# A change to a kernel

A Trainium2 kernel in raw Bass. Each change is traced through the code before it is run; then its result is given, and at the end why.

## The inputs

From the reference program:

~~~python
kernel_name = 'mk_conv_seq_d4_conv_nhwc256_c668d7'
~~~

The reference program's inputs, by name, type and shape:

~~~text
x: float32 [2, 64, 64, 256]
L0_conv_ln1_w: float32 [256]
L0_conv_ln1_b: float32 [256]
L0_conv_qkv_w: float32 [768, 256]
L0_conv_qkv_b: float32 [768]
L0_conv_proj_w: float32 [256, 256]
L0_conv_proj_b: float32 [256]
L0_conv_ln2_w: float32 [256]
L0_conv_ln2_b: float32 [256]
L0_conv_fc1_w: float32 [1024, 256]
L0_conv_fc1_b: float32 [1024]
L0_conv_fc2_w: float32 [256, 1024]
L0_conv_fc2_b: float32 [256]
L1_conv_w1: float32 [2, 8, 32, 32]
L1_conv_b1: float32 [2, 8, 32]
L1_conv_w2: float32 [2, 8, 32, 32]
L1_conv_b2: float32 [2, 8, 32]
L2_conv_qkv_w: float32 [256, 768]
L2_conv_qkv_b: float32 [768]
L2_conv_proj_w: float32 [256, 256]
L2_conv_proj_b: float32 [256]
L2_conv_n1_w: float32 [256]
L2_conv_n1_b: float32 [256]
L2_conv_n2_w: float32 [256]
L2_conv_n2_b: float32 [256]
L2_conv_mlp_w1: float32 [256, 512]
L2_conv_mlp_b1: float32 [512]
L2_conv_mlp_w2: float32 [512, 256]
L2_conv_mlp_b2: float32 [256]
L3_conv_gn_scale: float32 [256]
L3_conv_gn_bias: float32 [256]
L3_conv_w_qkv: float32 [256, 768]
L3_conv_w_out: float32 [256, 256]
L3_conv_b_out: float32 [256]
~~~

## The kernel

This version passes the check below. Parts that the changes do not touch are left out, as marked.

~~~python
import math
from contextlib import ExitStack
import numpy as np
import concourse.bass as bass
from concourse import mybir
F32 = mybir.dt.float32
F16 = mybir.dt.float16
BF16 = mybir.dt.bfloat16
ALU = mybir.AluOpType
ACT = mybir.ActivationFunctionType
AX = mybir.AxisListType
P = 128
B, H, W, C = 2, 64, 64, 256
T = B * H * W
GT = 512
# ... lines 16 to 18 left out
PR, PC = 8, 16
LN_EPS = 1e-5
OPERAND_SCALE = 16.0
PROB_SCALE = 1024.0
FREE = 1
class Phase:
# ... lines 25 to 32 left out
        for sem in self.used:
# ... lines 34 to 36 left out
    def sb(self, name, shape, dt=F32):
        return self.stack.enter_context(self.nc.sbuf_tensor(f"{self.name}_{name}", shape, dt))
    def ps(self, name, shape, dt=F32):
        return self.stack.enter_context(self.nc.psum_tensor(f"{self.name}_{name}", shape, dt))
    def sem(self, name):
        self.used.append(self.stack.enter_context(self.nc.semaphore(f"{self.name}_{name}")))
        return self.used[-1]
    def sems(self, name, n):
        return [self.sem(f"{name}{k}") for k in range(n)]
# ... lines 46 to 50 left out
class Chain:
    def __init__(self, eng, sem, start=0):
        self.eng, self.sem, self.start, self.n = eng, sem, start, 0
    def step(self, ins):
        ins.then_inc(self.sem, 1)
        self.n += 1
    def settle(self):
        self.eng.wait_ge(self.sem, self.start + self.n)
    def link(self, ins):
        self.step(ins)
        self.settle()
def row(ap):
    return ap.rearrange("(o n) -> o n", o=1).broadcast_to([P, ap.shape[0]])
def front_phase(nc, name, kind, x, ident, w_qkv, b_qk, b_v, gamma, beta, qk_out, v_out, heads,
                q_patches, group_affine=None, xn_out=None):
    hd = C // heads
    vw = 2 * hd + 1
    V_UNITS, QK_UNITS = 2, 4
    UNITS = V_UNITS + QK_UNITS
    with Phase(nc, name) as ph:
        idt = ph.sb("ident", [P, P])
# ... lines 72 to 95 left out
        consts = ph.sem("consts")
        bias_ready = ph.sem("bias_ready")
# ... lines 98 to 117 left out
        block = ph.block()
# ... lines 119 to 125 left out
        def _(sp):
# ... lines 127 to 148 left out
            for dst, src in loads:
                sp.dma_start(dst, src).then_inc(weights_in, 16)
# ... lines 151 to 163 left out
        def _(pool):
            pool.sem_inc(qk_lo, FREE)
            pool.memset(eps[:, :], LN_EPS).then_inc(consts, 1)
            for u in range(2):
                v = vs[u][:, :, :].rearrange("p t (h f) -> p (t h) f", f=vw)
                pool.memset(v[:, :, hd:hd + 1], OPERAND_SCALE).then_inc(consts, 1)
            with pool.Fori(0, GROUPS // 2) as i:
                for u in range(2):
                    g = 2 * i + u
                    for m in range(QK_UNITS):
                        pool.wait_ge(qk_hi, QK_UNITS * g + m + 1)
                        pool.tensor_tensor(qks[u][:, m, 1, :], lin[:, m, :], qks[u][:, m, 0, :],
                                           ALU.subtract).then_inc(qk_lo, 1)
        @block.tensor
        def _(pe):
# ... lines 179 to 204 left out
        def _(act):
            act.sem_inc(xt_ready, FREE)
            for u in range(2):
                act.sem_inc(qk_stored[u], FREE)
            act.wait_ge(weights_in, 16 * len(loads))
            act.wait_ge(consts, 3)
            if b_qk is not None:
                act.mul(qkb[:, :], qkb[:, :], OPERAND_SCALE).then_inc(bias_ready, 1)
                act.mul(vb[:, :], vb[:, :], OPERAND_SCALE).then_inc(bias_ready, 1)
                act.wait_ge(bias_ready, 2)
            with act.Fori(0, GROUPS // 2) as i:
                for u in range(2):
                    g = 2 * i + u
                    if kind == "layer":
                        act.wait_ge(var_ready, g + 1)
                        act.activation(std[:, :], mv[:, :, 1], ACT.Sqrt, bias=eps[:, :]).then_inc(std_ready, 1)
                    if kind == "arsinh":
                        steps = Chain(act, act_steps, 2 * g)
# ... lines 223 to 225 left out
                        act.activation(root[:, :, :], root[:, :, :], ACT.Sqrt, bias=1.0).then_inc(root_ready, 1)
# ... lines 227 to 229 left out
                    for c in range(CH):
# ... lines 231 to 233 left out
                        else:
                            ins = act.activation(xT[:, c, :], tp[c][:, :], ACT.Identity,
                                                 bias=bcol[:, c:c + 1], scale=gcol[:, c:c + 1])
# ... lines 237 to 239 left out
                    for m in range(QK_UNITS):
                        act.wait_ge(mm_ready, UNITS * g + V_UNITS + m + 1)
                        bank = mm[V_UNITS + m]
                        bias = qkb[:, m:m + 1] if b_qk is not None else 0.0
# ... lines 244 to 248 left out
                        act.activation(high, src, ACT.Identity, bias=bias, scale=OPERAND_SCALE).then_inc(qk_hi, 1)
        @block.vector
        def _(dve):
            dve.sem_inc(xn_ready, FREE)
            for u in range(2):
                dve.sem_inc(xn_stored[u], FREE)
            for u in range(2):
                dve.sem_inc(v_stored[u], FREE)
            if b_qk is not None:
                dve.wait_ge(bias_ready, 2)
            dve.wait_ge(consts, 3)
            own = {"layer": 2, "arsinh": 1, "group": 1}[kind] + 2 * V_UNITS
            with dve.Fori(0, GROUPS // 2) as i:
                for u in range(2):
                    g = 2 * i + u
                    steps = Chain(dve, dve_steps, own * g)
# ... lines 265 to 267 left out
                    if kind == "layer":
# ... lines 269 to 278 left out
                        for t in range(TPG):
                            last = dve.tensor_scalar(xn[u][:, t, :], x_in[u][:, t, :], mv[:, t, 0:1],
                                                     rstd[:, t:t + 1], ALU.subtract, ALU.mult)
                    if kind == "arsinh":
                        steps.link(dve.scalar_tensor_tensor(aux[:, :, :], x_in[u][:, :, :], -1.0, x_in[u][:, :, :],
                                                            ALU.mult, ALU.max))
                        dve.wait_ge(root_ready, g + 1)
                        dve.tensor_tensor(aux[:, :, :], aux[:, :, :], root[:, :, :], ALU.add).then_inc(sum_ready, 1)
                        dve.wait_ge(log_ready, g + 1)
                        last = dve.tensor_tensor(xn[u][:, :, :], aux[:, :, :], root[:, :, :], ALU.mult)
                    if kind == "group":
                        a = ab[u][:, 0:1, :].broadcast_to([P, TPG, C])
                        b = ab[u][:, 1:2, :].broadcast_to([P, TPG, C])
                        steps.link(dve.tensor_tensor(aux[:, :, :], x_in[u][:, :, :], a, ALU.mult))
                        last = dve.tensor_tensor(xn[u][:, :, :], aux[:, :, :], b, ALU.add)
                    last.then_inc(xn_ready, 1)
                    dve.wait_ge(xn_ready, g + 1 + FREE)
                    dve.sem_inc(x_used[u], 1)
                    dve.wait_ge(v_stored[u], 16 * i + FREE)
                    for k in range(V_UNITS):
                        dve.wait_ge(mm_ready, UNITS * g + k + 1)
                        src = mm[k][:, :].rearrange("p (t c) -> p t c", c=C)
                        dst = vlin[:, k, :].rearrange("p (t c) -> p t c", c=C)
                        if b_qk is not None:
                            bias = vb[:, :].rearrange("p (o c) -> p o c", o=1).broadcast_to([P, 2, C])
                            ins = dve.scalar_tensor_tensor(dst, src, OPERAND_SCALE, bias, ALU.mult, ALU.add)
                        else:
                            ins = dve.tensor_scalar(dst, src, OPERAND_SCALE, None, ALU.mult)
                        steps.link(ins)
                        whole = vlin[:, k, :].rearrange("p (h f) -> p h f", f=hd)
                        parts = vs[u][:, 2 * k:2 * k + 2, :].rearrange("p t (h f) -> p (t h) f", f=vw)
                        steps.link(dve.tensor_copy(parts[:, :, 0:hd], whole))
                        last = dve.tensor_tensor(parts[:, :, hd + 1:vw], whole, parts[:, :, 0:hd], ALU.subtract)
                    last.then_inc(v_split, 1)
                    dve.wait_ge(v_split, g + 1)
                    assert steps.n == own
def global_attention_phase(nc, name, qk, v, ident, out, heads, scale):
    S = H * W
    hd = C // heads
    vw = 2 * hd + 1
    assert 2 * hd == P
    QB = S // GT
    KT = S // P
    QT = GT // P
    KC = S // 512
    UNITS = QT * KC
    AHEAD = 3
    COL_STEP, ROW_STEP, COPY_STEP = 24, 26, 27
    LOW_START = 3
    HEADS = B * heads
    STAT = 256.0
    exp_scale = scale / OPERAND_SCALE ** 2
    def units_of(kt):
        upto = lambda x: min(x + -(-x // 4), UNITS)
        return range(upto(kt), upto(kt + 1))
    def by_pool(kt):
        return kt % 4 == 0
    def lows(kt):
        n = sum(by_pool(x) for x in range(kt + 1))
        return kt + 1 - n, n
    D_LOWS, P_LOWS = lows(KT - 1)
    with Phase(nc, name) as ph:
        idf = ph.sb("ident", [P, P])
        id16 = ph.sb("ident16", [P, P], F16)
        q_hl = [ph.sb(f"q_hl{u}", [P, S], F16) for u in range(2)]
        q_hm = [ph.sb(f"q_hm{u}", [P, S], F16) for u in range(2)]
        k_hh = [ph.sb(f"k_hh{u}", [P, S], F16) for u in range(2)]
        k_ll = [ph.sb(f"k_ll{u}", [P, S], F16) for u in range(2)]
        k_lc = [ph.sb(f"k_lc{u}", [P, S], F16) for u in range(2)]
        vt = [ph.sb(f"v{u}", [P, KT, vw], F16) for u in range(2)]
        o_head = [ph.sb(f"o{u}", [P, S // P, hd]) for u in range(2)]
        part_max = ph.sb("part_max", [P, QT, KC])
        neg_max = ph.sb("neg_max", [P, QT])
        max_cols = ph.sb("max_cols", [P, QT, P], F16)
        shift = ph.sb("shift", [P, 1])
        p32 = [ph.sb(f"p32_{k}", [P, GT]) for k in range(4)]
        p_hi = [ph.sb(f"p_hi{k}", [P, GT], F16) for k in range(4)]
        p_lo = [ph.sb(f"p_lo{k}", [P, GT], F16) for k in range(4)]
        o_low = ph.sb("o_low", [P, QT, hd])
        o_sum = ph.sb("o_sum", [P, QT, hd])
        rden = ph.sb("rden", [P, QT])
        st = [ph.ps(f"st{k}", [P, GT]) for k in range(4)]
        mx = [ph.ps(f"mx{k}", [P, 512]) for k in range(2)]
        o_ps = ph.ps("o_ps", [P, 2, 512])
# ... lines 363 to 365 left out
        consts = ph.sem("consts")
        head_loaded = ph.sems("head_loaded", 2)
        st_ready = ph.sem("st_ready")
        exp_done = ph.sem("exp_done")
# ... lines 370 to 379 left out
        head_stored = ph.sems("head_stored", 2)
        block = ph.block()
        LOADS = 8
        @block.sync
        def _(sp):
            def load(n, u):
# ... lines 386 to 394 left out
                for dst, src in parts:
                    sp.dma_start(dst, src).then_inc(head_loaded[u], 16)
# ... lines 397 to 399 left out
            for n in range(HEADS):
# ... lines 401 to 403 left out
                sp.dma_start(out[b * S:(b + 1) * S, h * hd:(h + 1) * hd].rearrange("(t p) f -> p t f", p=P),
                             o_head[u][:, :, :]).then_inc(head_stored[u], 16)
                if n + 2 <= HEADS:
                    load(n + 2, u)
            for u in range(2):
                sp.wait_ge(head_stored[u], 16 * (HEADS // 2) + FREE)
        @block.gpsimd
        def _(pool):
            pool.sem_inc(low_pool, FREE)
            with pool.Fori(0, HEADS // 2) as a:
                for u in range(2):
                    with pool.Fori(0, QB) as qb:
                        j = a * (2 * QB) + u * QB + qb
                        for kt in range(KT):
                            if by_pool(kt):
                                pool.wait_ge(exp_done, j * KT + kt + 5)
                                pool.tensor_tensor(p_lo[kt % 4][:, :], p32[kt % 4][:, :], p_hi[kt % 4][:, :],
                                                   ALU.subtract).then_inc(low_pool, 1)
        @block.tensor
        def _(pe):
# ... lines 424 to 437 left out
            def values(j, kt, u):
                d, p = lows(kt)
                if by_pool(kt):
                    pe.wait_ge(low_pool, j * P_LOWS + p + FREE)
                else:
                    pe.wait_ge(low_dve, j * D_LOWS + d + LOW_START)
                if kt == 0:
                    pe.wait_ge(block_out, j + FREE)
                for tq in range(QT):
                    o = o_ps[:, tq // 2, (tq % 2) * vw:(tq % 2 + 1) * vw]
                    pe.matmul(o, p_hi[kt % 4][:, tq * P:(tq + 1) * P], vt[u][:, kt, :],
                              start=(kt == 0 and tq % 2 == 0), stop=(kt == KT - 1), skip_group_check=True)
                    last = pe.matmul(o[:, 0:hd + 1], p_lo[kt % 4][:, tq * P:(tq + 1) * P], vt[u][:, kt, 0:hd + 1],
                                     start=False, stop=(kt == KT - 1), skip_group_check=True)
                if kt == KT - 1:
                    last.then_inc(block_done, 1)
            def scores(base, kt, u, q0):
                pe.wait_ge(exp_done, base + kt + 1)
                pe.matmul(st[kt % 4][:, :], k_hh[u][:, kt * P:(kt + 1) * P],
                          q_hl[u][:, bass.ds(q0, GT)], start=True, stop=False)
                pe.matmul(st[kt % 4][:, :], k_lc[u][:, kt * P:(kt + 1) * P],
                          q_hm[u][:, bass.ds(q0, GT)], start=False, stop=True).then_inc(st_ready, 1)
# ... lines 460 to 472 left out
            pe.wait_ge(consts, 5)
# ... lines 474 to 487 left out
        def _(act):
            act.sem_inc(exp_done, 4)
            act.wait_ge(consts_in, 16)
            act.activation(id16[:, :], idf[:, :], ACT.Copy).then_inc(consts, 1)
            act.wait_ge(consts, 5)
            with act.Fori(0, HEADS // 2) as a:
                for u in range(2):
                    with act.Fori(0, QB) as qb:
                        j = a * (2 * QB) + u * QB + qb
                        for kt in range(KT):
# ... lines 498 to 504 left out
                            act.activation(p32[kt % 4][:, :], st[kt % 4][:, :], ACT.Exp, bias=shift[:, :],
                                           scale=exp_scale)
                            act.activation(p_hi[kt % 4][:, :], st[kt % 4][:, :], ACT.Exp, bias=shift[:, :],
                                           scale=exp_scale).then_inc(exp_done, 1)
        @block.vector
        def _(dve):
            dve.sem_inc(low_dve, LOW_START)
            for u in range(2):
                dve.sem_inc(head_stored[u], FREE)
            dve.sem_inc(block_out, FREE)
            OWN = 4
# ... lines 516 to 519 left out
            def max_to_cols(mj, steps):
                dve.wait_ge(mx_read, (mj + 1) * UNITS)
                steps.link(dve.tensor_reduce(neg_max[:, :], part_max[:, :, :], AX.X, ALU.max, negate=True))
                steps.link(dve.tensor_scalar(max_cols[:, :, hd], neg_max[:, :], 1.0 / STAT, None, ALU.mult))
                dve.scalar_tensor_tensor(max_cols[:, :, hd + 1], neg_max[:, :], 1.0 / STAT, max_cols[:, :, hd],
                                         ALU.mult, ALU.subtract).then_inc(cols_ready, 1)
            def rows_to_q(mj, u, q0):
                dve.wait_ge(rows_ready, mj + 1)
                dve.tensor_copy(q_hm[u][hd:P, bass.ds(q0, GT)], row_ps[hd:P, :]).then_inc(q_ready, 1)
            def low(j, kt):
                if by_pool(kt):
                    return
                dve.wait_ge(exp_done, j * KT + kt + 5)
                dve.tensor_tensor(p_lo[kt % 4][:, :], p32[kt % 4][:, :], p_hi[kt % 4][:, :],
                                  ALU.subtract).then_inc(low_dve, 1)
            def attend(a, j, u, qb, u_next, q_next):
                steps = Chain(dve, dve_steps, 2 + OWN * j)
# ... lines 537 to 545 left out
                sums = o_ps[:, :, 0:2 * vw].rearrange("p b (t f) -> p b t f", f=vw)
# ... lines 547 to 550 left out
                den = rden[:, :].rearrange("p (t o) -> p t o", o=1).broadcast_to([P, QT, hd])
                dve.wait_ge(head_stored[u], 16 * a + FREE)
                dve.tensor_tensor(o_head[u][:, bass.ds(qb * QT, QT), :], o_sum[:, :, :], den,
                                  ALU.mult).then_inc(block_out, 1)
# ... lines 555 to 557 left out
            dve.memset(max_cols[:, :, :], 0.0).then_inc(consts, 1)
            dve.memset(shift[:, :], math.log(PROB_SCALE)).then_inc(consts, 1)
            dve.wait_ge(zeroed, 2)
            for u in range(2):
                dve.memset(k_lc[u][hd:hd + 2, :], STAT).then_inc(consts, 1)
            dve.wait_ge(consts, 5)
            for k in range(UNITS):
                reduce_unit(0, k)
            max_to_cols(0, Chain(dve, dve_steps, 0))
# ... lines 567 to 572 left out
PATCHES = (H // PR) * (W // PC)
MASKED = -1e30
def window(k):
    wr, wc = PR + k - 1, PC + k - 1
    rows = P // wc
    return wr, wc, rows, -(-wr // rows)
def patch_origin(t, k):
    half = k // 2
    r, c = PR * (t // (W // PC)), PC * (t % (W // PC))
    wr, wc, _, _ = window(k)
    return r, c, min(max(r - half, 0), H - wr), min(max(c - half, 0), W - wc)
def neighbour_masks(k):
    wr, wc, _, _ = window(k)
    out = np.full((3, 3, PR, PC, wr, wc), MASKED, np.float32)
    for vr, tr in enumerate((0, 1, H // PR - 1)):
        for vc, tc in enumerate((0, 1, W // PC - 1)):
            r0, c0, kr0, kc0 = patch_origin(tr * (W // PC) + tc, k)
            for r in range(PR):
                a = min(max(r0 + r - k // 2, 0), H - k) - kr0
                for c in range(PC):
                    b = min(max(c0 + c - k // 2, 0), W - k) - kc0
                    out[vr, vc, r, c, a:a + k, b:b + k] = 0.0
    return (out.reshape(9, P, wr * wc).view(np.uint32) >> 16).astype(np.uint16)
def local_attention_phase(nc, name, qk, v, ident, masks, out, heads, k, scale):
    S = H * W
    hd = C // heads
    vw = 2 * hd + 1
    assert 4 * hd == P
    wr, wc, cr, NC = window(k)
# ... lines 602 to 609 stand in the diff
    with Phase(nc, name) as ph:
        idt = ph.sb("ident", [P, P])
        idb = ph.sb("identb", [P, P], BF16)
        mask = ph.sb("mask", [P, 9, keys], BF16)
        q4 = [ph.sb(f"q{u}", [P, S], F16) for u in range(2)]
# ... lines 615 to 635 stand in the diff
        exp_done = ph.sem("exp_done")
        pt_ready = ph.sem("pt_ready")
# ... lines 638 to 649 stand in the diff
                b, h = n // heads, n % heads
                toks = slice(b * S, (b + 1) * S)
                flat = lambda x: x[:, :, :].rearrange("p r c -> p (r c)")
                for x in range(2):
                    sp.dma_start(q4[u][2 * hd * x:2 * hd * (x + 1), :],
                                 qk[0, h, :, :, toks].rearrange("s d n -> (s d) n")).then_inc(head_loaded[u], 16)
                for x in range(4):
                    sp.dma_start(flat(k4[u])[hd * x:hd * (x + 1), :],
                                 qk[1, h, x // 2, :, toks]).then_inc(head_loaded[u], 16)
            def load_v(b, x):
                img = v[b * S:(b + 1) * S, x * HG * vw:(x + 1) * HG * vw].rearrange("(r c) f -> r c f", c=W)
                for t in range(PATCHES):
                    _, _, r0, c0 = patch_origin(t, k)
                    for ch in range(NC):
# ... lines 664 to 680 stand in the diff
                    load_head(n + 2, u)
                if (n + 1) % HG == 0 and n + 1 + heads - HG < B * heads:
                    load_v(n // heads + 1, n % heads // HG)
            for u in range(2):
                sp.wait_ge(head_stored[u], 16 * (B * heads // 2) + FREE)
        def bodies(eng):
            with eng.Fori(0, B) as b:
# ... lines 688 to 812 stand in the diff
    FT = w1.shape[1] // P if mlp else 0
    with Phase(nc, name) as ph:
        idt = ph.sb("ident", [P, P])
        wp = ph.sb("wp", [P, CH, C])
        bp = ph.sb("bp", [P, C])
        a_in = [ph.sb(f"a{u}", [P, TPG, C]) for u in range(2)]
        x_in = [ph.sb(f"x{u}", [P, TPG, C]) for u in range(2)]
        res = ph.sb("res", [P, TPG, C])
        y = [ph.sb(f"y{u}", [P, TPG, C]) for u in range(2)]
        aT = ph.sb("aT", [P, CH, GT])
        xn = ph.sb("xn", [P, TPG, C])
        aux = ph.sb("aux", [P, TPG, C])
        root = ph.sb("root", [P, TPG, C])
        res2 = ph.sb("res2", [P, TPG, C])
        stats = ph.sb("stats", [P, TPG, 6])
        mv = ph.sb("mv", [P, TPG, 2])
        std = ph.sb("std", [P, TPG])
        rstd = ph.sb("rstd", [P, TPG])
        eps = ph.sb("eps", [P, 1])
        tp = [ph.ps(f"tp{c}", [P, GT]) for c in range(CH)]
        op = [ph.ps(f"op{c}", [P, 512]) for c in range(2)]
        fp = [ph.ps(f"fp{c}", [P, 512]) for c in range(2)]
        if mlp:
            gcol, bcol = ph.sb("gamma", [P, CH]), ph.sb("beta", [P, CH])
            w1s, b1s = ph.sb("w1", [P, CH, FT * P]), ph.sb("b1", [P, FT])
# ... lines 838 to 841 left out
        consts = ph.sem("consts")
        loaded = ph.sems("loaded", 2)
# ... lines 844 to 863 left out
        out_ready = ph.sem("out_ready")
        stored = ph.sems("stored", 2)
        block = ph.block()
# ... lines 867 to 877 left out
        def _(sp):
# ... lines 879 to 886 left out
            def store(g, u):
                sp.wait_ge(out_ready, g + 1 + FREE)
# ... lines 889 to 892 left out
            for dst, src in loads:
                sp.dma_start(dst, src).then_inc(weights_in, 16)
# ... lines 895 to 910 left out
        def _(pool):
            pool.wait_ge(weights_in, 16 * len(loads))
            pool.memset(eps[:, :], LN_EPS).then_inc(consts, 1)
            for i, u, g in groups(pool):
                pool.wait_ge(loaded[u], 16 * (1 + n_x) * (i + 1))
                pool.wait_ge(y_ready, g + FREE)
                pool.tensor_tensor(res[:, :, :], x_in[u][:, :, :],
                                   bp[:, :].rearrange("p (o c) -> p o c", o=1).broadcast_to([P, TPG, C]),
                                   ALU.add).then_inc(res_ready, 1)
                if mlp:
                    pool.wait_ge(y_ready, g + 1 + FREE)
                    pool.wait_ge(out_ready, g + FREE)
                    pool.tensor_tensor(res2[:, :, :], y[u][:, :, :],
                                       b2s[:, :].rearrange("p (o c) -> p o c", o=1).broadcast_to([P, TPG, C]),
                                       ALU.add).then_inc(res2_ready, 1)
        @block.tensor
        def _(pe):
            pe.wait_ge(weights_in, 16 * len(loads))
            def turn(src, done):
                for c in range(CH):
                    for t in range(TPG):
                        last = pe.transpose(tp[c][:, t * P:(t + 1) * P], src[:, t, c * P:(c + 1) * P], idt[:, :])
                    last.then_inc(done, 1)
# ... lines 934 to 941 left out
            for i, u, g in groups(pe):
# ... lines 943 to 946 left out
                pe.wait_ge(out_ready, g + FREE)
# ... lines 948 to 963 left out
        def _(act):
            act.sem_inc(xt_ready if mlp else at_ready, FREE)
            act.wait_ge(weights_in, 16 * len(loads))
            act.wait_ge(consts, 1)
            for i, u, g in groups(act):
                for c in range(CH):
                    act.wait_ge(a_turned, CH * g + c + 1)
                    act.activation(aT[:, c, :], tp[c][:, :], ACT.Copy).then_inc(at_ready, 1)
                if not mlp:
                    continue
                if kind == "layer":
                    act.wait_ge(var_ready, g + 1)
                    act.activation(std[:, :], mv[:, :, 1], ACT.Sqrt, bias=eps[:, :]).then_inc(std_ready, 1)
                else:
                    steps = Chain(act, act_steps, 2 * g)
                    act.wait_ge(y_ready, g + 1 + FREE)
                    steps.link(act.activation(root[:, :, :], y[u][:, :, :], ACT.Square))
                    act.activation(root[:, :, :], root[:, :, :], ACT.Sqrt, bias=1.0).then_inc(root_ready, 1)
# ... lines 982 to 984 left out
                for c in range(CH):
                    act.wait_ge(x_turned, CH * g + c + 1)
                    act.activation(xT[:, c, :], tp[c][:, :], ACT.Identity, bias=bcol[:, c:c + 1],
                                   scale=gcol[:, c:c + 1]).then_inc(xt_ready, 1)
# ... lines 989 to 992 left out
        def _(dve):
# ... lines 994 to 999 left out
            for i, u, g in groups(dve):
                steps = Chain(dve, dve_steps, own * g)
# ... lines 1002 to 1040 left out
def group_stats_phase(nc, name, x, ident, ones_blocks, scale, bias, affine):
    PER = GROUPS // B
    with Phase(nc, name) as ph:
        idt = ph.sb("ident", [P, P])
        ones = ph.sb("ones", [P, P])
        sc = ph.sb("scale", [P, CH])
        bi = ph.sb("bias", [P, CH])
# ... lines 1048 to 1057 left out
        sums = ph.ps("sums", [P, 512])
        consts_in = ph.sem("consts_in")
        consts = ph.sem("consts")
# ... lines 1061 to 1069 left out
        block = ph.block()
        @block.sync
        def _(sp):
            for dst, src in ((idt[:, :], ident), (ones[:, :], ones_blocks), (sc[:, :], scale), (bi[:, :], bias)):
                sp.dma_start(dst, src).then_inc(consts_in, 16)
            for g in range(GROUPS):
                u = g % 2
                if g >= 2:
                    sp.wait_ge(turned, CH * (g - 1))
                sp.dma_start(x_in[u][:, :, :], x[g * GT:(g + 1) * GT].rearrange("(t p) c -> p t c", p=P)).then_inc(loaded[u], 16)
            sp.wait_ge(ab_ready, 1)
            with nc.allow_non_contiguous_dma(reason="512 values a token group"):
                for g in range(GROUPS):
                    for k in range(2):
                        for c in range(CH):
                            sp.dma_start(affine[g, k, c * P:(c + 1) * P].rearrange("(p o) -> p o", o=1),
                                         ab[:, g // PER, c, k:k + 1]).then_inc(stored, 16)
            sp.wait_ge(stored, 16 * 2 * CH * GROUPS)
        @block.gpsimd
        def _(pool):
            pool.memset(eps[:, :], LN_EPS).then_inc(consts, 1)
        @block.tensor
        def _(pe):
            pe.wait_ge(consts_in, 64)
            for g in range(GROUPS):
                u = g % 2
                pe.wait_ge(loaded[u], 16 * (g // 2 + 1))
                if g >= 2:
                    pe.wait_ge(counted, CH * (g - 1))
                for c in range(CH):
                    for t in range(TPG):
                        last = pe.transpose(tp[CH * u + c][:, t * P:(t + 1) * P], x_in[u][:, t, c * P:(c + 1) * P], idt[:, :])
                    last.then_inc(turned, 1)
            n = B * CH
            flat = lambda v: v[:, :, :].rearrange("p b c -> p (b c)")
            for k, src in enumerate((mean, dev)):
                pe.wait_ge(to_sum, k + 1)
                pe.matmul(sums[:, k * n:(k + 1) * n], ones[:, :], flat(src), start=True, stop=True).then_inc(summed, 1)
        @block.scalar
        def _(act):
            act.wait_ge(consts, 1)
            act.wait_ge(to_sum, 3)
            act.activation(var[:, :, :], var[:, :, :], ACT.Sqrt, bias=eps[:, :]).then_inc(std_ready, 1)
        @block.vector
        def _(dve):
            steps = Chain(dve, steps_done)
# ... lines 1116 to 1138 left out
            biases = bi[:, :].rearrange("p (o c) -> p o c", o=1).broadcast_to([P, B, CH])
# ... lines 1140 to 1153 left out
    both = lambda m: np.kron(np.eye(B), m).astype(np.float32)
    ph = 2 * np.pi * np.outer(n, U0 + v) / H
# ... lines 1156 to 1170 left out
def w_transform_phase(nc, name, x, matrix, out, residual=None):
    inverse = residual is not None
    STEPS = H // FEW
    with Phase(nc, name) as ph:
# ... lines 1175 to 1184 left out
        block = ph.block()
# ... lines 1186 to 1192 left out
        def _(sp):
            def load(i, u):
                if inverse:
                    sp.dma_start(x_in[u][:, :, :], packed(x, i, u)).then_inc(loaded[u], 16)
                for b in range(B):
                    dst = (r_in if inverse else x_in)[u][b * W:(b + 1) * W, :, :]
# ... lines 1199 to 1218 left out
        def _(pe):
            pe.wait_ge(m_loaded, 16)
            with pe.Fori(0, STEPS // 2) as i:
                for u in range(2):
                    pe.wait_ge(loaded[u], per * (i + 1))
                    for k in range(2):
                        pe.matmul(pr[2 * u + k][:, :], m[:, :], x_in[u][:, 2 * k:2 * k + 2, :].rearrange("p n c -> p (n c)"),
                                  start=True, stop=True).then_inc(done, 1)
        @block.vector
        def _(dve):
            for u in range(2):
                dve.sem_inc(stored[u], FREE)
            with dve.Fori(0, STEPS // 2) as i:
                for u in range(2):
                    dve.wait_ge(stored[u], 16 * n_out * i + FREE)
                    for k in range(2):
                        part = lambda t: t[u][:, 2 * k:2 * k + 2, :].rearrange("p n c -> p (n c)")
                        dve.wait_ge(done, 2 * (2 * i + u) + k + 1)
                        if inverse:
                            ins = dve.tensor_tensor(part(y), pr[2 * u + k][:, :], part(r_in), ALU.add)
                        else:
                            ins = dve.tensor_copy(part(y), pr[2 * u + k][:, :])
                        ins.then_inc(copied, 1)
def frequency_phase(nc, name, a, ident, fwd_h, inv_h, w_mix, b_mix, g):
# ... lines 1243 to 1249 left out
    with Phase(nc, name) as ph:
        idt = ph.sb("ident", [P, P])
# ... lines 1252 to 1272 left out
        consts = ph.sem("consts")
# ... lines 1274 to 1284 left out
        block = ph.block()
        MIX = 12
        CONSTS = 5
# ... lines 1288 to 1291 left out
        def _(sp):
# ... lines 1293 to 1323 left out
        def _(pe):
# ... lines 1325 to 1361 left out
        def _(act):
# ... lines 1363 to 1369 left out
            for n, j, i in unit_loop(act):
                for m in range(MIX):
                    layer, c, part = m // 6, m % 6 // 2, m % 2
                    act.wait_ge(mixed, n * MIX + m + 1)
                    if layer == 0:
                        act.activation(o1[:, part, c * NM:(c + 1) * NM], mp[m % 2][:, 0:NM], ACT.Relu,
                                       bias=bm[:, 0, part, j:j + 1]).then_inc(mix_read, 1)
# ... lines 1377 to 1415 left out
def build(nc, a, out):
# ... lines 1417 to 1422 left out
    NHL, HDL, NHG, HDG = 8, C // 8, 4, C // 4
# ... lines 1424 to 1492 left out
~~~

## The check

Each version is built for the chip and then run in the instruction-level simulator with its race detector on. The run must end, and the outputs must be finite and agree with the reference within bounds. A version can fail by a data race, a semaphore race, a deadlock, NaN or inf, wrong values, a read of memory that it has not written, or a refusal by the build. The simulator fills memory that was never written with NaN and refuses most reads of bytes that still belong to an earlier tile.

## Change 1, to the kernel above

~~~diff
--- before.py
+++ after.py
@@ -602,8 +602,11 @@
     keys, ck = wr * wc, cr * wc
     HG = 4
     NHG = heads // HG
-    UN = PATCHES // 2
-    N = 2 * UN
+    N = 2 * PATCHES
+    SB = 4
+    QUADS = N // 4
+    PARTS = 4
+    TWO = 2
     exp_scale = scale / OPERAND_SCALE ** 2
     def rows_of(ch):
         return min(cr, wr - cr * ch)
@@ -615,21 +618,21 @@
         k4 = [ph.sb(f"k{u}", [P, H, W], F16) for u in range(2)]
         vwin = [ph.sb(f"v{x}", [P, PATCHES * NC, HG * vw], F16) for x in range(NHG)]
         o_head = [ph.sb(f"o{u}", [P, PATCHES, hd]) for u in range(2)]
-        neg_max = ph.sb("neg_max", [P, 2, 2])
-        bias = ph.sb("bias", [P, 2, 2])
-        p32 = [ph.sb(f"p{x}", [P, 2, NC * ck]) for x in range(2)]
-        p_hi = [ph.sb(f"ph{x}", [P, 2, NC * P], F16) for x in range(2)]
-        p_lo = [ph.sb(f"pl{x}", [P, 2, NC * P], F16) for x in range(2)]
-        o_low = ph.sb("o_low", [P, 4, hd])
-        o_sum = ph.sb("o_sum", [P, 4, hd])
-        rden = ph.sb("rden", [P, 4])
-        sc = [ph.ps(f"sc{x}", [P, 2, 512]) for x in range(2)]
-        pt = ph.ps("pt", [P, 2, 512])
+        neg_max = ph.sb("neg_max", [P, SB])
+        bias = ph.sb("bias", [P, SB])
+        p32 = [ph.sb(f"p{x}", [P, NC * ck]) for x in range(SB)]
+        p_hi = [ph.sb(f"ph{x}", [P, NC * P], F16) for x in range(SB)]
+        p_lo = [ph.sb(f"pl{x}", [P, NC * P], F16) for x in range(SB)]
+        o_low = [ph.sb(f"o_low{x}", [P, 4, hd]) for x in range(2)]
+        o_sum = [ph.sb(f"o_sum{x}", [P, 4, hd]) for x in range(2)]
+        rden = [ph.sb(f"rden{x}", [P, 4]) for x in range(2)]
+        sc = [ph.ps(f"sc{x}", [P, 512]) for x in range(SB)]
+        pt = [ph.ps(f"pt{x}", [P, 512]) for x in range(2)]
         ov = [ph.ps(f"ov{x}", [P, 512]) for x in range(2)]
         consts_in = ph.sem("consts_in")
         consts = ph.sem("consts")
         head_loaded = ph.sems("head_loaded", 2)
-        v_loaded = ph.sems("v_loaded", NHG)
+        v_loaded = [ph.sems(f"v_loaded{x}_", PARTS) for x in range(NHG)]
         sc_ready = ph.sem("sc_ready")
         max_ready = ph.sem("max_ready")
         bias_ready = ph.sem("bias_ready")
@@ -638,12 +641,14 @@
         hi_ready = ph.sem("hi_ready")
         lo_ready = ph.sem("lo_ready")
         pv_done = ph.sem("pv_done")
-        norm_steps = ph.sem("norm_steps")
+        low_copied = ph.sem("low_copied")
+        inverted = ph.sem("inverted")
+        sums_read = ph.sem("sums_read")
         out_ready = ph.sem("out_ready")
         head_stored = ph.sems("head_stored", 2)
         block = ph.block()
-        BODIES = B * heads // 2
         PAIRS = HG // 2
+        CONSTS = 1 + SB + NHG
         @block.sync
         def _(sp):
             def load_head(n, u):
@@ -664,17 +669,18 @@
                         n = rows_of(ch)
                         a = r0 + cr * ch
                         sp.dma_start(vwin[x][0:n * wc, t * NC + ch, :],
-                                     img[a:a + n, c0:c0 + wc, :]).then_inc(v_loaded[x], 16)
+                                     img[a:a + n, c0:c0 + wc, :]).then_inc(v_loaded[x][t * PARTS // PATCHES], 16)
+            load_head(0, 0)
             sp.dma_start(idt[:, :], ident).then_inc(consts_in, 16)
             sp.dma_start(mask[:, :, :], masks.rearrange("v p n -> p v n").bitcast(BF16)).then_inc(consts_in, 16)
-            for u in range(2):
-                load_head(u, u)
-            sp.wait_ge(consts, 5)
-            for x in range(NHG):
+            sp.wait_ge(consts, CONSTS)
+            load_v(0, 0)
+            load_head(1, 1)
+            for x in range(1, NHG):
                 load_v(0, x)
             for n in range(B * heads):
                 u = n % 2
-                sp.wait_ge(out_ready, (n + 1) * UN // 2 + FREE)
+                sp.wait_ge(out_ready, (n + 1) * QUADS // 2 + TWO)
                 sp.dma_start(out[n // heads, :, :, n % heads * hd:(n % heads + 1) * hd].rearrange("t p f -> p t f"),
                              o_head[u][:, :, :]).then_inc(head_stored[u], 16)
                 if n + 2 < B * heads:
@@ -688,125 +694,137 @@
                 for x in range(NHG):
                     with eng.Fori(0, PAIRS) as a:
                         yield b * (NHG * PAIRS) + x * PAIRS + a, b, x, a
-        def place(n):
-            return n // UN, n % UN
         @block.tensor
         def _(pe):
             pe.wait_ge(consts_in, 32)
-            pe.wait_ge(consts, 5)
+            pe.wait_ge(consts, CONSTS)
             def scores(pair, n):
-                u, un = place(n)
-                if un == 0:
+                u, t = n // PATCHES, n % PATCHES
+                if t == 0:
                     pe.wait_ge(head_loaded[u], 96 * (pair + 1))
                 pe.wait_ge(exp_done, pair * N + n + 1)
-                for j in range(2):
-                    t = 2 * un + j
-                    r, c, kr, kc = patch_origin(t, k)
-                    vr = 0 if r == 0 else 2 if r == H - PR else 1
-                    vc = 0 if c == 0 else 2 if c == W - PC else 1
-                    dst = sc[n % 2][:, j, 0:keys]
-                    pe.matmul(dst, q4[u][:, t * P:(t + 1) * P], k4[u][:, kr:kr + wr, kc:kc + wc],
-                              start=True, stop=False)
-                    last = pe.matmul(dst, idb[:, :], mask[:, 3 * vr + vc, :], start=False, stop=True)
-                last.then_inc(sc_ready, 1)
+                r, c, kr, kc = patch_origin(t, k)
+                vr = 0 if r == 0 else 2 if r == H - PR else 1
+                vc = 0 if c == 0 else 2 if c == W - PC else 1
+                dst = sc[n % SB][:, 0:keys]
+                pe.matmul(dst, q4[u][:, t * P:(t + 1) * P], k4[u][:, kr:kr + wr, kc:kc + wc],
+                          start=True, stop=False)
+                pe.matmul(dst, idb[:, :], mask[:, 3 * vr + vc, :], start=False, stop=True).then_inc(sc_ready, 1)
             def turn(pair, n):
-                pe.wait_ge(exp_done, pair * N + n + 3)
-                pe.wait_ge(lo_ready, pair * N + n + FREE)
-                for j in range(2):
-                    for ch in range(NC):
-                        last = pe.transpose(pt[0:ck, j, ch * P:(ch + 1) * P], p32[n % 2][:, j, ch * ck:(ch + 1) * ck],
-                                            idt[:, :])
+                pe.wait_ge(exp_done, pair * N + n + 1 + SB)
+                pe.wait_ge(lo_ready, pair * N + n - 1 + TWO)
+                for ch in range(NC):
+                    last = pe.transpose(pt[n % 2][0:ck, ch * P:(ch + 1) * P], p32[n % SB][:, ch * ck:(ch + 1) * ck],
+                                        idt[:, :])
                 last.then_inc(pt_ready, 1)
-            def values(pair, n, x, a):
-                u, un = place(n)
-                pe.wait_ge(lo_ready, pair * N + n + 1 + FREE)
-                quad = n // 2
-                if n % 2 == 0 and quad >= 2:
-                    pe.wait_ge(out_ready, pair * (N // 2) + quad - 1 + FREE)
-                elif n % 2 == 0:
-                    pe.wait_ge(out_ready, pair * (N // 2) + FREE)
-                for j in range(2):
-                    t = 2 * un + j
-                    o = ov[quad % 2][:, (2 * (n % 2) + j) * vw:(2 * (n % 2) + j + 1) * vw]
-                    for ch in range(NC):
-                        vv = vwin[x][0:ck, t * NC + ch, bass.ds(a * (2 * vw) + u * vw, vw)]
-                        first = n % 2 == 0 and j == 0 and ch == 0
-                        pe.matmul(o, p_hi[n % 2][0:ck, j, ch * P:(ch + 1) * P], vv,
-                                  start=first, stop=(ch == NC - 1), skip_group_check=True)
-                        vv = vwin[x][0:ck, t * NC + ch, bass.ds(a * (2 * vw) + u * vw, hd + 1)]
-                        last = pe.matmul(o[:, 0:hd + 1], p_lo[n % 2][0:ck, j, ch * P:(ch + 1) * P], vv,
-                                         start=False, stop=(ch == NC - 1), skip_group_check=True)
-                last.then_inc(pv_done, 1)
+            def values(pair, n, b, x, a):
+                u, t = n // PATCHES, n % PATCHES
+                if t % (PATCHES // PARTS) == 0:
+                    pe.wait_ge(v_loaded[x][t * PARTS // PATCHES], 16 * PATCHES * NC // PARTS * (b + 1))
+                pe.wait_ge(lo_ready, pair * N + n + 1 + TWO)
+                quad = n // 4
+                if n % 4 == 0:
+                    pe.wait_ge(sums_read, pair * QUADS + quad - 1 + TWO)
+                o = ov[quad % 2][:, (n % 4) * vw:(n % 4 + 1) * vw]
+                for ch in range(NC):
+                    vv = vwin[x][0:ck, t * NC + ch, bass.ds(a * (2 * vw) + u * vw, vw)]
+                    first = n % 4 == 0 and ch == 0
+                    pe.matmul(o, p_hi[n % SB][0:ck, ch * P:(ch + 1) * P], vv,
+                              start=first, stop=(ch == NC - 1), skip_group_check=True)
+                    vv = vwin[x][0:ck, t * NC + ch, bass.ds(a * (2 * vw) + u * vw, hd + 1)]
+                    last = pe.matmul(o[:, 0:hd + 1], p_lo[n % SB][0:ck, ch * P:(ch + 1) * P], vv,
+                                     start=False, stop=(ch == NC - 1), skip_group_check=True)
+                if n % 4 == 3:
+                    last.then_inc(pv_done, 1)
             for pair, b, x, a in bodies(pe):
-                pe.wait_ge(v_loaded[x], 16 * PATCHES * NC * (b + 1))
-                for n in range(-2, N + 1):
-                    if 0 <= n < N:
-                        turn(pair, n)
-                    if n + 2 < N:
-                        scores(pair, n + 2)
-                    if n >= 1:
-                        values(pair, n - 1, x, a)
+                for s in range(-3, N + 2):
+                    if s + 3 < N:
+                        scores(pair, s + 3)
+                    if 0 <= s < N:
+                        turn(pair, s)
+                    if s >= 2:
+                        values(pair, s - 2, b, x, a)
         @block.scalar
         def _(act):
-            act.sem_inc(exp_done, 2)
+            act.sem_inc(exp_done, SB)
             act.wait_ge(consts_in, 32)
             act.activation(idb[:, :], idt[:, :], ACT.Copy).then_inc(consts, 1)
             for pair, b, x, a in bodies(act):
-                for n in range(N + 1):
-                    if n < N:
-                        act.wait_ge(bias_ready, pair * N + n + 1)
-                        for j in range(2):
-                            last = act.activation(p32[n % 2][:, j, 0:keys], sc[n % 2][:, j, 0:keys], ACT.Exp,
-                                                  bias=bias[:, n % 2, j:j + 1], scale=exp_scale)
-                        last.then_inc(exp_done, 1)
-                    if n >= 1:
-                        m = n - 1
+                for s in range(N + 5):
+                    if s < N:
+                        act.wait_ge(bias_ready, pair * N + s + 1)
+                        act.activation(p32[s % SB][:, 0:keys], sc[s % SB][:, 0:keys], ACT.Exp,
+                                       bias=bias[:, s % SB:s % SB + 1], scale=exp_scale).then_inc(exp_done, 1)
+                    if 1 <= s <= N:
+                        m = s - 1
                         act.wait_ge(pt_ready, pair * N + m + 1)
-                        act.activation(p_hi[m % 2][0:ck, :, :], pt[0:ck, :, 0:NC * P], ACT.Copy).then_inc(hi_ready, 1)
+                        act.activation(p_hi[m % SB][0:ck, :], pt[m % 2][0:ck, 0:NC * P], ACT.Copy).then_inc(hi_ready, 1)
+                    if s >= 8 and s % 4 == 0:
+                        quad = s // 4 - 2
+                        act.wait_ge(pv_done, pair * QUADS + quad + 1)
+                        sums = ov[quad % 2][:, 0:4 * vw].rearrange("p (t f) -> p t f", f=vw)
+                        act.activation(o_low[quad % 2][:, :, :], sums[:, :, hd + 1:vw], ACT.Copy).then_inc(low_copied, 1)
         @block.vector
         def _(dve):
-            dve.sem_inc(lo_ready, FREE)
-            dve.sem_inc(out_ready, FREE)
-            for u in range(2):
-                dve.sem_inc(head_stored[u], FREE)
-            for x in range(2):
-                dve.memset(p32[x][:, :, :], 0.0).then_inc(consts, 1)
+            dve.sem_inc(lo_ready, TWO)
+            dve.sem_inc(sums_read, TWO)
             for x in range(NHG):
-                dve.memset(vwin[x][:, :, :], 0.0).then_inc(consts, 1)
-            dve.wait_ge(consts, 5)
+                dve.memset(vwin[x][:, NC - 1:PATCHES * NC:NC, :], 0.0).then_inc(consts, 1)
+            for x in range(SB):
+                dve.memset(p32[x][:, :], 0.0).then_inc(consts, 1)
+            dve.wait_ge(consts, CONSTS)
             def maxima(pair, n):
                 dve.wait_ge(sc_ready, pair * N + n + 1)
-                dve.tensor_reduce(neg_max[:, n % 2, :], sc[n % 2][:, :, 0:keys], AX.X, ALU.max,
+                dve.tensor_reduce(neg_max[:, n % SB:n % SB + 1], sc[n % SB][:, 0:keys], AX.X, ALU.max,
                                   negate=True).then_inc(max_ready, 1)
-                dve.wait_ge(max_ready, pair * N + n + 1)
-                dve.tensor_scalar(bias[:, n % 2, :], neg_max[:, n % 2, :], exp_scale, math.log(PROB_SCALE),
-                                  ALU.mult, ALU.add).then_inc(bias_ready, 1)
             def low(pair, n):
                 dve.wait_ge(hi_ready, pair * N + n + 1)
-                dve.tensor_tensor(p_lo[n % 2][0:ck, :, :], pt[0:ck, :, 0:NC * P], p_hi[n % 2][0:ck, :, :],
+                dve.tensor_tensor(p_lo[n % SB][0:ck, :], pt[n % 2][0:ck, 0:NC * P], p_hi[n % SB][0:ck, :],
                                   ALU.subtract).then_inc(lo_ready, 1)
-            def normalise(pair, n):
-                u, un = place(n)
-                quad = n // 2
-                steps = Chain(dve, norm_steps, (pair * (N // 2) + quad) * 3)
-                dve.wait_ge(pv_done, pair * N + n + 1)
-                sums = ov[quad % 2][:, 0:4 * vw].rearrange("p (t f) -> p t f", f=vw)
-                steps.step(dve.tensor_copy(o_low[:, :, :], sums[:, :, hd + 1:vw]))
-                steps.link(dve.reciprocal(rden[:, :], sums[:, :, hd]))
-                steps.link(dve.tensor_tensor(o_sum[:, :, :], sums[:, :, 0:hd], o_low[:, :, :], ALU.add))
-                den = rden[:, :].rearrange("p (t o) -> p t o", o=1).broadcast_to([P, 4, hd])
-                dve.tensor_tensor(o_head[u][:, 2 * un - 2:2 * un + 2, :], o_sum[:, :, :], den,
-                                  ALU.mult).then_inc(out_ready, 1)
+            def add_up(pair, quad):
+                x = quad % 2
+                sums = ov[x][:, 0:4 * vw].rearrange("p (t f) -> p t f", f=vw)
+                dve.wait_ge(pv_done, pair * QUADS + quad + 1)
+                dve.wait_ge(out_ready, pair * QUADS + quad - 1 + TWO)
+                dve.reciprocal(rden[x][:, :], sums[:, :, hd]).then_inc(inverted, 1)
+                dve.wait_ge(low_copied, pair * QUADS + quad + 1)
+                dve.tensor_tensor(o_sum[x][:, :, :], sums[:, :, 0:hd], o_low[x][:, :, :],
+                                  ALU.add).then_inc(sums_read, 1)
             for pair, b, x, a in bodies(dve):
+                maxima(pair, 0)
+                for s in range(N + 5):
+                    if s + 1 < N:
+                        maxima(pair, s + 1)
+                    if 1 <= s <= N:
+                        low(pair, s - 1)
+                    if s >= 8 and s % 4 == 0:
+                        add_up(pair, s // 4 - 2)
+        @block.gpsimd
+        def _(pool):
+            pool.sem_inc(out_ready, TWO)
+            for u in range(2):
+                pool.sem_inc(head_stored[u], FREE)
+            def biases(pair, n):
+                pool.wait_ge(max_ready, pair * N + n + 1)
+                pool.tensor_scalar(bias[:, n % SB:n % SB + 1], neg_max[:, n % SB:n % SB + 1], exp_scale,
+                                   math.log(PROB_SCALE), ALU.mult, ALU.add).then_inc(bias_ready, 1)
+            def normalise(pair, quad):
+                u, x, t = quad // (QUADS // 2), quad % 2, quad * 4 % PATCHES
+                pool.wait_ge(inverted, pair * QUADS + quad + 1)
+                pool.wait_ge(sums_read, pair * QUADS + quad + 1 + TWO)
+                den = rden[x][:, :].rearrange("p (t o) -> p t o", o=1).broadcast_to([P, 4, hd])
+                pool.tensor_tensor(o_head[u][:, t:t + 4, :], o_sum[x][:, :, :], den,
+                                   ALU.mult).then_inc(out_ready, 1)
+            for pair, b, x, a in bodies(pool):
                 for u in range(2):
-                    dve.wait_ge(head_stored[u], 16 * pair + FREE)
-                for n in range(N + 3):
-                    if n < N:
-                        maxima(pair, n)
-                    if 2 <= n < N + 2:
-                        low(pair, n - 2)
-                    if n >= 4 and n % 2 == 0:
-                        normalise(pair, n - 3)
+                    pool.wait_ge(head_stored[u], 16 * pair + FREE)
+                biases(pair, 0)
+                for s in range(N + 5):
+                    if s + 1 < N:
+                        biases(pair, s + 1)
+                    if s >= 9 and s % 4 == 1:
+                        normalise(pair, s // 4 - 2)
+                normalise(pair, QUADS - 1)
 def tail_phase(nc, name, kind, att, x, ident, w_proj, b_proj, out, patches,
                gamma=None, beta=None, w1=None, b1=None, w2=None, b2=None):
     mlp = kind != "none"
~~~

### Trace

1. The diff, hunk by hunk.
 - Constants: `UN` goes; `N = 2 * PATCHES`, `SB = 4`, `QUADS = N // 4`, `PARTS = 4`, `TWO = 2`.
 - Tiles: `sc` becomes 4 one-bank tiles and `pt` 2, with `ov` still 2. `p32`, `p_hi`, `p_lo` become 4 slots each; `o_low`, `o_sum`, `rden` 2 each. `neg_max`, `bias` become `[P, SB]`.
 - Semaphores: `v_loaded` becomes `NHG` x 4; `low_copied`, `inverted`, `sums_read` are new; `norm_steps` goes; `CONSTS = 1 + SB + NHG`.
 - SP: loads reordered, `v_loaded` indexed by part, store threshold `(n + 1) * QUADS // 2 + TWO`.
 - PE: one patch per unit; order is scores(s+3), turn(s), values(s-2).
 - ACT: exp(s), hi(s-1), and the `o_low` copy at s = 8, 12, ...
 - DVE: only the last chunk of `vwin` is zeroed; then maxima, low, `add_up`.
 - GpSimd: a new block with `biases` and `normalise`.

2. Sizes. `PATCHES` = 8 * 4 = 32, N = 64, `QUADS` = 16. `heads` is 8 from `NHL`, so hd = 32, vw = 65, `NHG` = 2, `PAIRS` = 2. PSUM: 4 + 2 + 2 = 8 banks, the same total as the removed 4 + 2 + 2. An `ov` bank uses 4 * 65 = 260 fp32 columns, under 512. `p32` keeps its bytes in total; the added SBUF is a few hundred bytes.

3. Do the constants add up? ACT increments once (`idb`), DVE twice for `vwin` and four times for `p32`, making 7. `CONSTS` = 1 + 4 + 2 = 7. DVE waits for 7 before maxima, so ACT's first write to `p32` (after `bias_ready`, after `max_ready`) follows the memsets.

4. Does leaving chunks below NC-1 unzeroed expose NaN? `rows_of(ch)` is `min(cr, wr - cr * ch)`. With NC = ceil(wr / cr), every chunk but the last has cr rows, hence cr * wc = ck partitions, exactly what `vwin[x][0:ck, ...]` reads. The slice `NC - 1:PATCHES * NC:NC` names each patch's last chunk, 32 of them. `load_v` comes after `sp.wait_ge(consts, CONSTS)`. The `p32` tail above `keys` stays zero from the full memset. Every byte read has a writer.

5. `v_loaded`. Part t*4//32 = t//8 gets 8 * NC DMAs, 128 * NC increments in total; the wait asks `16 * 32 * NC // 4 * (b + 1)` = 128 * NC * (b+1), a full total. It is met at t = 0, 8, 16, 24, before the part's first use. The refill for b = 1 follows an `out_ready` wait covering all four heads of the group, so all readers and waits of b = 0 are past. `head_loaded` is 6 * 16 = 96 per head, as waited.

6. `sc` and `exp_done`. Start 4. scores(n) waits pN+n+1, so exp(n-4) is complete; unit 0 waits 1, unit 3 waits 4, unit 4 waits 5 and needs exp(0). exp(n-4) itself follows `bias_ready` and `max_ready`, closing the DVE read of the bank. turn(n) waits pN+n+5, so exp(n) has finished.

7. `pt`. turn(n) waits `lo_ready` pN+n-1+2, start 2, so low(n-2) is done, and low(n-2) follows hi(n-2) by `hi_ready`. Both readers of `pt[n % 2]` are through. ACT and DVE read `pt` one after the other.

8. Four-slot SBUF tiles. exp(n) rewrites `p32[n % 4]`: it needs scores(n), issued at step n-3 behind turn(n-4); the Trainium skill (tensor engine page) states that matmuls complete in program order. hi(n) needs `pt_ready` of turn(n), behind values(n-3), hence values(n-4), and low(n-2) is awaited there. low(n) follows hi(n), covering `p_lo`. `neg_max[n % 4]`: maxima(n) follows `sc_ready` n, exp(n-4), bias(n-4). `bias[n % 4]` has the same chain. Reuse across the pair boundary continues, as 64 is a multiple of 4.

9. Quads. values at n % 4 == 0 waits `sums_read` pQ+quad-1+2: quad 0 waits 1, quad 2 waits 3 and needs add_up(0). That sum waited for `low_copied`, so ACT is finished with the bank; the reciprocal is earlier in DVE's FIFO. `start` is set only on a quad's first matmul; the other slices use disjoint columns whose bits it cleared. add_up waits `out_ready` quad-1+2, so normalise(quad-2) has read `rden` and `o_sum`. `o_low[x]` is rewritten only after pv_done(quad), whose matmuls waited add_up(quad-2). normalise waits `inverted` quad+1 and `sums_read` quad+1+2, covering both operands.

10. Trip counts. ACT and DVE run s = 0..68; s % 4 == 0 from 8 to 68 gives quads 0..15. Pool has s = 9..65, quads 0..14, plus `normalise(pair, QUADS - 1)`. PE runs s to 65, values to 63; `pv_done` fires 16 times. SP's head n waits 8(n+1)+2, matching. `normalise` maps quad 8 to u = 1, t = 0, and quad 15 to t = 28.

11. Is there a cycle? PE step s needs at most exp(s), low(s-2). exp(s) needs maxima(s) at DVE step s-1 (scores(s) was PE step s-3), behind low(s-3) and perhaps add_up in step s-2. add_up(0) at DVE s = 8 needs values(3) (PE step 5) and ACT's copy at s = 8, behind hi(7), PE step 7. PE step 7 needs exp(7), low(5): both earlier. Pool bias(9) at s = 8 needs maxima(9), placed before add_up(0). Pool's normalise(0) comes at s = 9 after bias(10), itself needing maxima(10) at DVE s = 9, behind add_up(0), which does not need it. At a pair start Pool waits `head_stored` 16*pair+1; SP's stores need only `out_ready` of finished quads. No cycle appears.

12. GpSimd operands: `neg_max`, `bias`, `rden`, `o_sum`, `o_head` are all SBUF, so the no-PSUM rule holds. No Pool instruction reads another Pool output. `o_head[u]` is rewritten after the prior store's semaphore. SP reads it only past `out_ready`.

13. New concurrency on `ov[x]`: ACT's copy `sums[:, :, hd + 1:vw]` and DVE's `dve.reciprocal(rden[x][:, :], sums[:, :, hd])` both wait only for the same `pv_done`. Nothing orders them; the removed code had both on DVE. They are two reads of one bank and all quadrants. The Trainium skill (PSUM page) says that on silicon two engines reading one bank and quadrant at once collide. As a data race it has no write; bytes are disjoint columns. Whether the simulator's detector counts two reads is not settled by the printed lines. This stays open.

14. Weighing. Slots, thresholds, counts and zeroing all close. The riskiest access is the pair of reads in step 13; in memory terms it is harmless, since the next writer is held by `sums_read`, which follows both. The sole route to failure found is a bank-conflict report on read against read, possible but less likely than a run without complaint. The forecast is a pass.

Verdict before the run: it passes the check (chance of passing: 73 in 100).

### Result

The version failed with a data race.

~~~text
PsumBankConflict: PSUM bank conflict (core 0): DVE READ(l0_ov0) and the earlier Activation READ(l0_ov0) both use PSUM bank 6, partitions 0-31, and nothing orders them: the earlier instruction is Activation instruction #197 and engine DVE is only synchronized with Activation instructions through #196.
Prior Instruction I-5960 : ACT Activation wait:S[l0_pv_done]>=R[Activation_tmp_5957] out=[dt.float32@l0_o_low0_set:[[128, 128], [1, 128]]] in=[dt.float32@l0_ov0_set+33:[[512, 128], [65, 4], [1, 32]], 0, 1, 0] func=ActivationFunctionType.Copy  update:S[l0_low_copied]++1
Current Instruction I-6911 : DVE Reciprocal wait:S[l0_out_ready]>=R[DVE_tmp_6907] out=[dt.float32@l0_rden0_set:[[4, 128], [1, 4]]] in=[dt.float32@l0_ov0_set+32:[[512, 128], [65, 4]]]  update:S[l0_inverted]++1
~~~

## Trying a fix

Step 13 found it: bank 6 is `ov[0]`, read by Activation instruction #197, the `o_low` copy, and by DVE's `reciprocal`. DVE is synchronized only through #196, because its `low_copied` wait stands below the `reciprocal`; it has to stand above both DVE reads.

~~~diff
--- before.py
+++ after.py
@@ -787,6 +787,6 @@
                 dve.wait_ge(pv_done, pair * QUADS + quad + 1)
                 dve.wait_ge(out_ready, pair * QUADS + quad - 1 + TWO)
+                dve.wait_ge(low_copied, pair * QUADS + quad + 1)
                 dve.reciprocal(rden[x][:, :], sums[:, :, hd]).then_inc(inverted, 1)
-                dve.wait_ge(low_copied, pair * QUADS + quad + 1)
                 dve.tensor_tensor(o_sum[x][:, :, :], sums[:, :, 0:hd], o_low[x][:, :, :],
                                   ALU.add).then_inc(sums_read, 1)
~~~

The copy now completes before either DVE read of its `ov` bank, and `sums_read` still holds the next matmuls behind all three. No count or tile changes. The copy waits for `pv_done` and never for `inverted`, so no cycle is added. `sc` and `pt` readers are already chained by `bias_ready` and `hi_ready`. A second fault hidden behind this one is the remaining risk; a pass is likely. Chance of passing: 88 in 100.

The patched version passed the check.

The run confirms that the pair no longer conflicts and that the check finds no second fault behind it; the patched version was not run on a chip. The patch cures the fault: ACT's copy now completes before DVE's first read of the bank. It gives up only the overlap of the copy with `reciprocal`. The `pv_done` wait is now implied by `low_copied`. Having ACT wait for `inverted` before the copy would order the pair too, so the try's "has to" is too strong; that form was not run.

## Why change 1 failed

The Trainium skill's PSUM page gives the rule: two engines may not touch one bank and quadrant at once, two reads included, whatever the bytes. Before the change both reads were on DVE, so no second engine read the bank.

A chip would be exposed too: the page reports a hardware error and mostly wrong data when ScalarE and VectorE reads overlap there. This kernel on a chip: not run.

The trace in hindsight. Step 13 found the exact pair and the missing order, then set it aside: "As a data race it has no write; bytes are disjoint columns." It left open whether two reads count. The PSUM page it cited includes reads against reads and disjoint columns of a bank, and the result reports the conflict as a data race.

Step 14 then called the pair "harmless" in memory terms because `sums_read` holds the next writer. That orders PE's later writes and says nothing about the two readers.

Step 9 likewise closed quads without asking whether ACT's copy and the reciprocal were ordered.

Step 13's "both wait only for the same `pv_done`" is inexact: DVE also waits for `out_ready`, which does not order the pair. Step 11's "needs at most exp(s), low(s-2)" leaves out the `sums_read` wait of the `values` call that opens a quad; that wait closes no cycle.

Step 2's "few hundred bytes" of added SBUF is low. The second `o_low` and `o_sum` tiles add 512 bytes per partition each and the second `rden` 16, so 1040 in all; this does not affect the result.

To carry over. When a change puts accesses to one PSUM bank and quadrant on two engines, check that semaphore waits, directly or through a chain, order every such pair, reads against reads and disjoint columns included. A shared wait on the producer gives no order between the two readers.
